# Residual mixture-of-experts feed-forward block with a gated shared expert

A Trainium2 kernel in raw Bass, and a series of changes to it. Each change is traced through the code, then its result is given.

The kernel adds to `x` a gated sum of eight SwiGLU experts and a shared expert, in nine passes of eight units each, a unit being one 128-wide slice of F and one half of the batch. Operands are split into a high and a low FP32R part, so nearly every product is three matmuls that accumulate in one PSUM bank; the last unit's down projection runs in plain FP32 and is merged with the transposed result. The tensor engine runs gate and up matmuls two units ahead of the `down` matmuls, the scalar engine applies SiLU and makes high parts, the vector engine multiplies and makes the hidden low parts, and gpsimd prepares the next expert's low parts and scaled tokens. Weights are double-buffered in `w_raw`, `w_hi` and `w_lo`, and the gate, up and hidden banks alternate between two. All order between engines and DMA queues comes from counting semaphores with explicit `wait_ge` lines.

## The reference

~~~python
import numpy as np
import jax
import jax.numpy as jnp
def _softmax(x, axis=-1):
    return jax.nn.softmax(x, axis=axis)
def _gelu(x):
    return jax.nn.gelu(x, approximate=True)
def _silu(x):
    return jax.nn.silu(x)
def _sigmoid(x):
    return jax.nn.sigmoid(x)
def _layernorm(x, axis=-1, eps=1e-05):
    m = jnp.mean(x, axis=axis, keepdims=True)
    v = jnp.var(x, axis=axis, keepdims=True)
    return (x - m) / jnp.sqrt(v + eps)
def _scatter_add(tgt, idx, src, axis=0):
    return tgt.at[idx].add(src)
def _segment_sum(src, seg, n):
    return jax.ops.segment_sum(src, seg, n)
kernel_name = 'mk_cond_resid_d1_seqx_r8_4de8da'
def setup_inputs(seed: int=0):
    np.random.seed(seed)
    _w = jnp.asarray
    def _rec_inputs():
        import jax
        import jax.numpy as jnp
        _rk = jax.random.key(seed)
        x = -0.0005207 + 1.001 * jax.random.normal(jax.random.fold_in(_rk, 1), (8, 128, 128), jnp.float32)
        _lenS = 128 - jax.random.randint(jax.random.fold_in(_rk, 7), (8,), 0, max(1, 128 // 4) + 1, jnp.int32)
        _lenS2 = 128 - jax.random.randint(jax.random.fold_in(_rk, 8), (8,), 0, max(1, 128 // 4) + 1, jnp.int32)
        fside_Bx8_0 = jax.random.uniform(jax.random.fold_in(_rk, 11), (8, 8), jnp.float32, 0.0, 0.556406)
        condB_sharedgateprob = jax.random.uniform(jax.random.fold_in(_rk, 12), (8,), jnp.float32, 0.0, 0.794948)
        return (x, fside_Bx8_0, condB_sharedgateprob)
    x, fside_Bx8_0, condB_sharedgateprob = _rec_inputs()
    def _L0_cond_setup():
        import jax, jax.numpy as jnp
        import numpy as np
        E, B, S, D, F = (8, 2, 128, 128, 512)
        key = jax.random.key(seed)
        ks = jax.random.split(key, 9)
        sc_d = 1.0 / np.sqrt(D)
        sc_f = 1.0 / np.sqrt(F)
        hidden_states = jax.random.normal(ks[0], (B, S, D), dtype=jnp.float32)
        gating_probs = jax.nn.softmax(jax.random.normal(ks[1], (B, E), dtype=jnp.float32), axis=-1)
        shared_gate_prob = jax.nn.sigmoid(jax.random.normal(ks[2], (B, 1), dtype=jnp.float32))
        Wg = jax.random.normal(ks[3], (E, D, F), dtype=jnp.float32) * sc_d
        Wu = jax.random.normal(ks[4], (E, D, F), dtype=jnp.float32) * sc_d
        Wd = jax.random.normal(ks[5], (E, F, D), dtype=jnp.float32) * sc_f
        Sg = jax.random.normal(ks[6], (D, F), dtype=jnp.float32) * sc_d
        Su = jax.random.normal(ks[7], (D, F), dtype=jnp.float32) * sc_d
        Sd = jax.random.normal(ks[8], (F, D), dtype=jnp.float32) * sc_f
        return {'hidden_states': hidden_states, 'gating_probs': gating_probs, 'shared_gate_prob': shared_gate_prob, 'Wg': Wg, 'Wu': Wu, 'Wd': Wd, 'Sg': Sg, 'Su': Su, 'Sd': Sd}
    _L0_cond_all = _L0_cond_setup()
    _L0_cond_in = {k: v for k, v in _L0_cond_all.items() if k in ('Wg', 'Wu', 'Wd', 'Sg', 'Su', 'Sd')}
    del _L0_cond_all
    return {'x': x, 'fside_Bx8_0': fside_Bx8_0, 'condB_sharedgateprob': condB_sharedgateprob, 'L0_cond_Wg': _L0_cond_in['Wg'], 'L0_cond_Wu': _L0_cond_in['Wu'], 'L0_cond_Wd': _L0_cond_in['Wd'], 'L0_cond_Sg': _L0_cond_in['Sg'], 'L0_cond_Su': _L0_cond_in['Su'], 'L0_cond_Sd': _L0_cond_in['Sd']}
def reference(x, fside_Bx8_0, condB_sharedgateprob, L0_cond_Wg, L0_cond_Wu, L0_cond_Wd, L0_cond_Sg, L0_cond_Su, L0_cond_Sd):
    import jax
    import jax.numpy as jnp
    def _L0_cond_ref(hidden_states, gating_probs, shared_gate_prob, Wg, Wu, Wd, Sg, Su, Sd):
        import jax, jax.numpy as jnp
        import numpy as np
        E, B, S, D, F = (8, 2, 128, 128, 512)
        h = hidden_states
        g = jnp.einsum('bsd,edf->ebsf', h, Wg)
        u = jnp.einsum('bsd,edf->ebsf', h, Wu)
        expert_outs = jnp.einsum('ebsf,efd->ebsd', jax.nn.silu(g) * u, Wd)
        expert_output = jnp.einsum('be,ebsd->bsd', gating_probs, expert_outs)
        shared = jnp.einsum('bsf,fd->bsd', jax.nn.silu(h @ Sg) * (h @ Su), Sd)
        sg = shared_gate_prob[:, :, None]
        return (1.0 - sg) * expert_output + sg * shared
    x = x + _L0_cond_ref(x, fside_Bx8_0, condB_sharedgateprob[:, None], L0_cond_Wg, L0_cond_Wu, L0_cond_Wd, L0_cond_Sg, L0_cond_Su, L0_cond_Sd)
    return x
_drawn_inputs = setup_inputs
def setup_inputs(seed=0):
    import zlib
    import numpy as np
    out = dict(_drawn_inputs(seed))
    spreads = {}
    factors = {}
    for name, (base, spread) in spreads.items():
        noise = np.random.default_rng([zlib.crc32(name.encode()), seed]).standard_normal(out[name].shape)
        drawn = base * np.exp(spread * noise) if base else spread * noise
        out[name] = jnp.asarray(drawn.astype(out[name].dtype))
    for name, factor in factors.items():
        out[name] = (out[name] * factor).astype(out[name].dtype)
    return out
~~~

## The kernel

This version passes the check below.

~~~python
from contextlib import ExitStack
import concourse.bass as bass
from concourse import mybir
FP32 = mybir.dt.float32
FP32R = mybir.dt.float32r
BF16 = mybir.dt.bfloat16
ALU = mybir.AluOpType
ACT = mybir.ActivationFunctionType
P = 128
HALVES = 2
LAG = 2
BANKS = 2
HB = 4
BLK = 32
NAT = [(0, 0), (0, 1), (1, 0), (2, 0)]
GATE, UP, DOWN = range(3)
DMA = 16
WARM_UP = 6
WARM_BETWEEN = 2
def build(nc, x, gates, shared_gate, Wg, Wu, Wd, Sg, Su, Sd, out):
    B, S, D = x.shape
    E, _, F = Wg.shape
    assert S == P and D == P and F % P == 0
    NF = F // P
    UNITS = NF * HALVES
    HBATCH = B // HALVES
    N = HBATCH * S
    NQ = N // P
    PER = P // HBATCH
    HALF_N = N // 2
    HALF_Q = NQ // 2
    MID = (E - 2) // 2
    LAST = (E + 1) * UNITS - 1
    PREPARE = [("slice", 0), ("half", 0)] + [("slice", n) for n in range(1, NF)] + [("half", 1)]
    assert E % 2 == 0 and NF == 4 and UNITS % HB == 0 and UNITS % BANKS == 0 and NQ == 4
    assert LAG == BANKS and HB > LAG and UNITS == LAG + len(PREPARE)
    ctx = ExitStack()
    with ctx:
        def sbuf(name, shape, dtype):
            return ctx.enter_context(nc.sbuf_tensor(name, shape, dtype))
        def sem(name):
            return ctx.enter_context(nc.semaphore(name))
        x_nat = sbuf("x_nat", [P, HALVES, NQ, D], FP32)
        x_t = sbuf("x_t", [P, HALVES, N], FP32)
        x_hi = sbuf("x_hi", [P, HALVES, N], FP32R)
        x_lo = sbuf("x_lo", [P, HALVES, N], FP32R)
        xs = sbuf("xs", [P, HALVES, N], FP32)
        xs_hi = [sbuf(f"xs_hi{i}", [P, HALVES, N], FP32R) for i in range(2)]
        xs_lo = [sbuf(f"xs_lo{i}", [P, HALVES, N], FP32R) for i in range(2)]
        w_raw = [sbuf(f"w_raw{i}", [P, 3, NF, P], FP32) for i in range(2)]
        w_hi = [sbuf(f"w_hi{i}", [P, 3, NF, P], FP32R) for i in range(2)]
        w_lo = [sbuf(f"w_lo{i}", [P, 3, NF, P], FP32R) for i in range(2)]
        silu = [sbuf(f"silu{i}", [P, N], FP32) for i in range(BANKS)]
        h_hi = [sbuf(f"h_hi{i}", [P, N], FP32R) for i in range(HB)]
        h_lo = [sbuf(f"h_lo{i}", [P, N], FP32R) for i in range(HB)]
        h_last = sbuf("h_last", [P, N], FP32)
        gates_sb = sbuf("gates_sb", [P, B, E], FP32)
        sg_sb = sbuf("sg_sb", [P, B], FP32)
        not_sg = sbuf("not_sg", [P, B], FP32)
        coef = sbuf("coef", [P, E, B], FP32)
        ident = sbuf("ident", [P, P], FP32)
        zeros = sbuf("zeros", [P, N], BF16)
        table = sbuf("table", [P, 1], FP32)
        base_t = sbuf("base_t", [P, HALVES, N], FP32)
        y_t = sbuf("y_t", [P, HALVES, N], FP32)
        y_blk = sbuf("y_blk", [P, N], FP32)
        out_sb = sbuf("out_sb", [P, NQ, D], FP32)
        def banks(name, n):
            return [ctx.enter_context(nc.psum_tensor(f"{name}{i}", [P, N], FP32)) for i in range(n)]
        y_ps = banks("y_ps", HALVES)
        g_ps = banks("g_ps", BANKS)
        u_ps = banks("u_ps", BANKS)
        h_ps = banks("h_ps", BANKS)
        first_ps = [y_ps[0], h_ps[0]]
        nat_ps = [g_ps[1], u_ps[0], y_ps[0]]
        x_loaded = [sem(f"x_loaded{h}") for h in range(HALVES)]
        sg_loaded = sem("sg_loaded")
        gates_loaded = sem("gates_loaded")
        first_w_loaded = [sem(f"first_w_loaded{k}") for k in range(3)]
        w_loaded = [sem(f"w_loaded{i}") for i in range(2)]
        zeros_set = sem("zeros_set")
        ident_zeroed = sem("ident_zeroed")
        ident_built = sem("ident_built")
        one_minus = sem("one_minus")
        coef_ready = sem("coef_ready")
        x_transposed = sem("x_transposed")
        x_hi_done = sem("x_hi_done")
        x_lo_done = sem("x_lo_done")
        x_t_done = sem("x_t_done")
        first_act_hi = sem("first_act_hi")
        first_dve_hi = sem("first_dve_hi")
        first_dve_lo = sem("first_dve_lo")
        first_pool_lo = sem("first_pool_lo")
        base_scaled = sem("base_scaled")
        base_done = sem("base_done")
        xs_done = sem("xs_done")
        xs_hi_done = sem("xs_hi_done")
        xs_lo_done = sem("xs_lo_done")
        w_hi_done = sem("w_hi_done")
        w_lo_done = sem("w_lo_done")
        gate_done = sem("gate_done")
        up_done = sem("up_done")
        silu_done = sem("silu_done")
        hidden_done = sem("hidden_done")
        h_hi_done = sem("h_hi_done")
        h_lo_done = sem("h_lo_done")
        down_done = sem("down_done")
        y0_ready = sem("y0_ready")
        y0_turned = sem("y0_turned")
        y1_ready = sem("y1_ready")
        nat_done = sem("nat_done")
        nat_copied = [sem(f"nat_copied{p}") for p in range(3)]
        blocks_stored = [sem(f"blocks_stored{c}") for c in range(P // BLK)]
        out_stored = [sem(f"out_stored{k}") for k in range(2)]
        x_view = x.rearrange("b s d -> (b s) d").rearrange("(h p q) d -> h p q d", h=HALVES, q=NQ)
        out_view = out.rearrange("b s d -> (b s) d").rearrange("(h p q) d -> h p q d", h=HALVES, q=NQ)
        def in_slices(w):
            return w.rearrange("d (n j) -> d n j", j=P)
        def in_rows(w):
            return w.rearrange("(n p) d -> p n d", p=P)
        def f32(t):
            return t.bitcast(FP32)
        def tokens(t):
            return t.rearrange("p (q b r) -> p q b r", q=NQ, b=HBATCH)
        def by_batch(c):
            return c.unsqueeze(1).unsqueeze(3).to_broadcast([P, NQ, HBATCH, PER])
        block = ctx.enter_context(nc.Block())
        @block.sync
        def _(sp):
            sp.dma_start(w_raw[0][:, GATE, :, :], in_slices(Sg)).then_inc(first_w_loaded[GATE], DMA)
            sp.dma_start(w_raw[0][:, UP, :, :], in_slices(Su)).then_inc(first_w_loaded[UP], DMA)
            sp.dma_start(x_nat[:, 1, :, :], x_view[1]).then_inc(x_loaded[1], DMA)
            sp.dma_start(w_raw[0][:, DOWN, :, :], in_rows(Sd)).then_inc(first_w_loaded[DOWN], DMA)
            def load_expert(r, buf):
                sp.dma_start(w_raw[buf][:, GATE, :, :], in_slices(Wg[r])).then_inc(w_loaded[buf], DMA)
                sp.dma_start(w_raw[buf][:, UP, :, :], in_slices(Wu[r])).then_inc(w_loaded[buf], DMA)
                sp.dma_start(w_raw[buf][:, DOWN, :, :], in_rows(Wd[r])).then_inc(w_loaded[buf], DMA)
            load_expert(0, 1)
            sp.wait_ge(first_act_hi, 2)
            sp.wait_ge(first_dve_hi, 3)
            sp.wait_ge(first_dve_lo, 1)
            sp.wait_ge(first_pool_lo, 5)
            load_expert(1, 0)
            with sp.Fori(0, E // 2 - 1) as i:
                sp.wait_ge(w_lo_done, 2 * NF * i + NF)
                load_expert(2 * i + 2, 1)
                sp.wait_ge(w_lo_done, 2 * NF * i + 2 * NF)
                load_expert(2 * i + 3, 0)
            sp.wait_ge(y0_turned, 1)
            for c in range(P // BLK):
                to = out_view[0][:, :, c * BLK:(c + 1) * BLK].rearrange("(s j) q d -> j q s d", j=BLK)
                sp.dma_start(to, y_blk[c * BLK:(c + 1) * BLK, :].rearrange("j (q s d) -> j q s d", q=NQ, d=BLK))\
                  .then_inc(blocks_stored[c], DMA)
            sp.wait_ge(nat_copied[0], 1)
            sp.dma_start(out_view[1][:, 0:HALF_Q, :], out_sb[:, 0:HALF_Q, :]).then_inc(out_stored[0], DMA)
            for c in range(P // BLK):
                sp.wait_ge(blocks_stored[c], DMA)
            sp.wait_ge(out_stored[0], DMA)
            sp.wait_ge(out_stored[1], DMA)
        @block.gpsimd
        def _(pool):
            pool.memset(ident[:, :], 0.0).then_inc(ident_zeroed, 1)
            pool.wait_ge(ident_zeroed, 1)
            pool.affine_select(out=ident[:, :], in_=ident[:, :], compare_op=ALU.not_equal, fill=1.0,
                               base=0, pattern=[[-1, P]], channel_multiplier=1).then_inc(ident_built, 1)
            pool.dma_start(sg_sb[:, :], shared_gate.partition_broadcast(P)).then_inc(sg_loaded, DMA)
            pool.dma_start(gates_sb[:, :, :], gates.partition_broadcast(P)).then_inc(gates_loaded, DMA)
            def first_lo(k, n, m):
                pool.tensor_tensor(w_lo[0][:, k, n:m, :], w_raw[0][:, k, n:m, :],
                                   f32(w_hi[0][:, k, n:m, :]), ALU.subtract).then_inc(first_pool_lo, 1)
            pool.wait_ge(first_act_hi, 1)
            first_lo(GATE, 2, 4)
            pool.wait_ge(first_act_hi, 2)
            first_lo(UP, 0, 2)
            pool.wait_ge(first_dve_hi, 2)
            first_lo(UP, 2, 4)
            pool.wait_ge(first_dve_hi, 3)
            first_lo(DOWN, 0, 1)
            first_lo(DOWN, 1, 4)
            def whole_tokens(h):
                pool.wait_ge(x_hi_done, h + 2)
                pool.wait_ge(x_lo_done, h + 2)
                pool.tensor_tensor(x_t[:, h, :], f32(x_hi[:, h, :]), f32(x_lo[:, h, :]), ALU.add)\
                    .then_inc(x_t_done, 1)
            def prepare(e, buf, halves_before, slices_before, first=False):
                for h in range(HALVES):
                    if first:
                        whole_tokens(h)
                        pool.wait_ge(x_t_done, h + 1)
                    else:
                        pool.wait_ge(xs_hi_done, halves_before - HALVES + h + 1)
                        pool.wait_ge(xs_lo_done, halves_before - HALVES + h + 1)
                    c = coef[:, e - 1, h * HBATCH:(h + 1) * HBATCH]
                    pool.tensor_tensor(tokens(xs[:, h, :]), tokens(x_t[:, h, :]), by_batch(c), ALU.mult)\
                        .then_inc(xs_done, 1)
                def slice_lo(n):
                    pool.wait_ge(w_hi_done, slices_before + n + 1)
                    pool.tensor_tensor(w_lo[buf][:, :, n, :], w_raw[buf][:, :, n, :],
                                       f32(w_hi[buf][:, :, n, :]), ALU.subtract).then_inc(w_lo_done, 1)
                def half_lo(h):
                    pool.wait_ge(xs_hi_done, halves_before + h + 1)
                    pool.tensor_tensor(xs_lo[buf][:, h, :], xs[:, h, :], f32(xs_hi[buf][:, h, :]),
                                       ALU.subtract).then_inc(xs_lo_done, 1)
                for kind, n in PREPARE:
                    (slice_lo if kind == "slice" else half_lo)(n)
            pool.wait_ge(coef_ready, 1)
            prepare(1, 1, 0, 0, first=True)
            with pool.Fori(0, E // 2 - 1) as i:
                for q in range(2):
                    prepare(2 * i + 2 + q, q, 2 * HALVES * i + HALVES * (q + 1),
                            2 * NF * i + NF * (q + 1))
            prepare(E, 0, HALVES * (E - 1), NF * (E - 1))
            for h in range(HALVES):
                pool.wait_ge(base_scaled, h + 1)
                pool.tensor_tensor(base_t[:, h, :], base_t[:, h, :], x_t[:, h, :], ALU.add)\
                    .then_inc(base_done, 1)
        @block.scalar
        def _(act):
            act.dma_start(x_nat[:, 0, :, :], x_view[0]).then_inc(x_loaded[0], DMA)
            act.wait_ge(zeros_set, 1)
            act.activation(table[:, :], zeros[:, 0:1], ACT.Silu)
            def first_hi(k, n, m):
                act.wait_ge(first_w_loaded[k], DMA)
                act.activation(w_hi[0][:, k, n:m, :], w_raw[0][:, k, n:m, :], ACT.Copy)\
                   .then_inc(first_act_hi, 1)
            for i in range(2):
                act.wait_ge(x_transposed, i + 1)
                act.activation(x_hi[:, 0, i * HALF_N:(i + 1) * HALF_N], first_ps[i][:, 0:HALF_N], ACT.Copy)\
                   .then_inc(x_hi_done, 1)
            first_hi(GATE, 2, 4)
            first_hi(UP, 0, 2)
            def second_x_hi():
                act.wait_ge(x_transposed, 3)
                act.activation(x_hi[:, 1, :], y_ps[1][:, :], ACT.Copy).then_inc(x_hi_done, 1)
            def xs_hi_half(h, buf, halves_before):
                act.wait_ge(xs_done, halves_before + h + 1)
                act.activation(xs_hi[buf][:, h, :], xs[:, h, :], ACT.Copy).then_inc(xs_hi_done, 1)
            def w_hi_slice(n, buf, loads):
                act.wait_ge(w_loaded[buf], 3 * DMA * loads)
                act.activation(w_hi[buf][:, :, n, :], w_raw[buf][:, :, n, :], ACT.Copy)\
                   .then_inc(w_hi_done, 1)
            def silu_of(n, k):
                act.wait_ge(gate_done, n + 1)
                act.activation(silu[k % BANKS][:, :], g_ps[k % BANKS][:, :], ACT.Silu)\
                   .then_inc(silu_done, 1)
            def hidden_hi(n, k):
                act.wait_ge(hidden_done, n + 1)
                act.activation(h_hi[k % HB][:, :], h_ps[k % BANKS][:, :], ACT.Copy)\
                   .then_inc(h_hi_done, 1)
            def split_next(k, buf, halves_before, loads):
                kind, n = PREPARE[k - LAG]
                if kind == "slice":
                    w_hi_slice(n, buf, loads)
                else:
                    xs_hi_half(n, buf, halves_before)
            def routed_units(base, nxt):
                for k in range(UNITS):
                    silu_of(base + k, k)
                    if nxt is not None and k == LAG:
                        act.wait_ge(down_done, base)
                    if nxt is not None and k >= LAG:
                        split_next(k, *nxt)
                    if nxt is not None or k < UNITS - 1:
                        hidden_hi(base + k, k)
            for k in range(BANKS):
                silu_of(k, k)
            hidden_hi(0, 0)
            second_x_hi()
            hidden_hi(1, 1)
            for k in range(BANKS, UNITS):
                silu_of(k, k)
                split_next(k, 1, 0, 1)
                hidden_hi(k, k)
            with act.Fori(0, E // 2 - 1) as i:
                base = 2 * UNITS * i + UNITS
                routed_units(base, (0, 2 * HALVES * i + HALVES, i + 1))
                routed_units(base + UNITS, (1, 2 * HALVES * i + 2 * HALVES, i + 2))
            routed_units((E - 1) * UNITS, (0, (E - 1) * HALVES, E // 2))
            routed_units(E * UNITS, None)
            act.wait_ge(nat_done, 1)
            act.activation(out_sb[:, 0:HALF_Q, :],
                           nat_ps[0][:, 0:HALF_N].rearrange("p (q d) -> p q d", q=HALF_Q), ACT.Copy)\
               .then_inc(nat_copied[0], 1)
            act.wait_ge(nat_done, 3)
            act.activation(out_sb[:, NQ - 1, :], nat_ps[2][:, 0:D], ACT.Copy).then_inc(nat_copied[2], 1)
            act.wait_ge(nat_copied[1], 1)
            act.wait_ge(nat_copied[2], 1)
            act.dma_start(out_view[1][:, HALF_Q:NQ, :], out_sb[:, HALF_Q:NQ, :]).then_inc(out_stored[1], DMA)
        @block.vector
        def _(dve):
            dve.memset(zeros[:, :], 0.0).then_inc(zeros_set, 1)
            def first_hi(k, n, m):
                dve.tensor_copy(w_hi[0][:, k, n:m, :], w_raw[0][:, k, n:m, :]).then_inc(first_dve_hi, 1)
            dve.wait_ge(first_w_loaded[GATE], DMA)
            first_hi(GATE, 0, 2)
            dve.wait_ge(first_dve_hi, 1)
            dve.tensor_tensor(w_lo[0][:, GATE, 0:2, :], w_raw[0][:, GATE, 0:2, :],
                              f32(w_hi[0][:, GATE, 0:2, :]), ALU.subtract).then_inc(first_dve_lo, 1)
            for i in range(2):
                cols = slice(i * HALF_N, (i + 1) * HALF_N)
                dve.wait_ge(x_hi_done, i + 1)
                dve.tensor_tensor(x_lo[:, 0, cols], first_ps[i][:, 0:HALF_N], f32(x_hi[:, 0, cols]),
                                  ALU.subtract).then_inc(x_lo_done, 1)
            dve.wait_ge(first_w_loaded[UP], DMA)
            first_hi(UP, 2, 4)
            dve.wait_ge(first_w_loaded[DOWN], DMA)
            first_hi(DOWN, 0, 4)
            def hidden(n, k, first=False, to=None):
                dve.wait_ge(silu_done, n + 1)
                dve.wait_ge(up_done, n + 1)
                if not first:
                    dve.wait_ge(h_lo_done, n - BANKS + 1)
                dve.tensor_tensor((to or h_ps[k % BANKS])[:, :], silu[k % BANKS][:, :], u_ps[k % BANKS][:, :],
                                  ALU.mult).then_inc(hidden_done, 1)
            def hidden_lo(n, k):
                dve.wait_ge(h_hi_done, n + 1)
                dve.tensor_tensor(h_lo[k % HB][:, :], h_ps[k % BANKS][:, :], f32(h_hi[k % HB][:, :]),
                                  ALU.subtract).then_inc(h_lo_done, 1)
            def scale_base(h):
                dve.wait_ge(down_done, NF * (h + 1))
                c = sg_sb[:, h * HBATCH:(h + 1) * HBATCH]
                dve.tensor_tensor(tokens(base_t[:, h, :]), tokens(y_ps[h][:, :]), by_batch(c), ALU.mult)\
                   .then_inc(base_scaled, 1)
            hidden(0, 0, first=True)
            hidden(1, 1, first=True)
            hidden_lo(0, 0)
            dve.wait_ge(x_hi_done, 3)
            dve.tensor_tensor(x_lo[:, 1, :], y_ps[1][:, :], f32(x_hi[:, 1, :]), ALU.subtract)\
               .then_inc(x_lo_done, 1)
            dve.wait_ge(sg_loaded, DMA)
            dve.tensor_scalar(not_sg[:, :], sg_sb[:, :], -1.0, 1.0, ALU.mult, ALU.add)\
               .then_inc(one_minus, 1)
            dve.wait_ge(gates_loaded, DMA)
            dve.wait_ge(one_minus, 1)
            dve.tensor_tensor(coef[:, :, :].rearrange("p e b -> p b e"), gates_sb[:, :, :],
                              not_sg[:, :].unsqueeze(2).to_broadcast([P, B, E]), ALU.mult)\
               .then_inc(coef_ready, 1)
            for k in range(2, UNITS):
                hidden(k, k)
                hidden_lo(k - 1, k - 1)
            for k in range(UNITS):
                hidden(UNITS + k, k)
                hidden_lo(UNITS + k - 1, (k - 1) % UNITS)
                if k == 0:
                    scale_base(0)
                if k == 3:
                    scale_base(1)
            with dve.Fori(2, E) as e:
                for k in range(UNITS):
                    hidden(UNITS * e + k, k)
                    hidden_lo(UNITS * e + k - 1, (k - 1) % UNITS)
            for k in range(UNITS - 1):
                hidden(UNITS * E + k, k)
                hidden_lo(UNITS * E + k - 1, (k - 1) % UNITS)
                if k == NF + 1:
                    dve.wait_ge(down_done, LAST + 1 - NF)
                    dve.wait_ge(base_done, 1)
                    dve.tensor_tensor(y_t[:, 0, :], y_ps[0][:, :], base_t[:, 0, :], ALU.add)\
                       .then_inc(y0_ready, 1)
                if k == NF + 2:
                    dve.wait_ge(y0_ready, 1)
                    dve.transpose(y_blk[:, :], y_t[:, 0, :]).then_inc(y0_turned, 1)
            hidden_lo(LAST - 1, UNITS - 2)
            hidden(LAST, UNITS - 1, to=h_last)
            dve.wait_ge(down_done, LAST)
            dve.wait_ge(base_done, 2)
            for i in range(2):
                cols = slice(i * HALF_N, (i + 1) * HALF_N)
                dve.tensor_tensor(y_t[:, 1, cols], y_ps[1][:, cols], base_t[:, 1, cols], ALU.add)\
                   .then_inc(y1_ready, 1)
            dve.wait_ge(nat_done, 2)
            dve.tensor_copy(out_sb[:, HALF_Q, :], nat_ps[1][:, 0:D]).then_inc(nat_copied[1], 1)
        @block.tensor
        def _(pe):
            def warm(n):
                for _ in range(n):
                    pe.matmul(u_ps[1][:, :], zeros[:, 0:P], zeros[:, :], start=True, stop=True)
            pe.wait_ge(zeros_set, 1)
            warm(WARM_UP)
            pe.wait_ge(ident_built, 1)
            def down(n, k, buf, begin=False):
                f, h = k % NF, k // NF
                hi, lo = w_hi[buf][:, DOWN, f, :], w_lo[buf][:, DOWN, f, :]
                pe.wait_ge(h_hi_done, n + 1)
                pe.matmul(y_ps[h][:, :], lo, h_hi[k % HB][:, :], start=begin, stop=False,
                          skip_group_check=True)
                pe.matmul(y_ps[h][:, :], hi, h_hi[k % HB][:, :], start=False, stop=False,
                          skip_group_check=True)
                pe.wait_ge(h_lo_done, n + 1)
                pe.matmul(y_ps[h][:, :], hi, h_lo[k % HB][:, :], start=False,
                          stop=f == NF - 1, skip_group_check=True)\
                  .then_inc(down_done, 1)
            pe.wait_ge(x_loaded[0], DMA)
            for i in range(2):
                for q in range(HALF_Q):
                    last = pe.transpose(first_ps[i][:, q * P:(q + 1) * P], x_nat[:, 0, i * HALF_Q + q, :],
                                        ident[:, :])
                last.then_inc(x_transposed, 1)
            warm(WARM_BETWEEN)
            pe.wait_ge(first_dve_hi, 1)
            for i in range(2):
                cols = slice(i * HALF_N, (i + 1) * HALF_N)
                pe.wait_ge(x_hi_done, i + 1)
                for f in range(BANKS):
                    pe.matmul(g_ps[f][:, cols], w_hi[0][:, GATE, f, :], x_hi[:, 0, cols], start=i == 0,
                              stop=False, skip_group_check=True)
            pe.wait_ge(first_dve_lo, 1)
            for f in range(BANKS):
                pe.matmul(g_ps[f][:, :], w_lo[0][:, GATE, f, :], x_hi[:, 0, :], start=False, stop=False,
                          skip_group_check=True)
            pe.wait_ge(x_lo_done, 2)
            for f in range(BANKS):
                pe.matmul(g_ps[f][:, :], w_hi[0][:, GATE, f, :], x_lo[:, 0, :], start=False, stop=True,
                          skip_group_check=True).then_inc(gate_done, 1)
            pe.wait_ge(first_act_hi, 2)
            for f in range(BANKS):
                pe.matmul(u_ps[f][:, :], w_hi[0][:, UP, f, :], x_hi[:, 0, :], start=True, stop=False,
                          skip_group_check=True)
            for f in range(BANKS):
                pe.matmul(u_ps[f][:, :], w_hi[0][:, UP, f, :], x_lo[:, 0, :], start=False, stop=False,
                          skip_group_check=True)
            pe.wait_ge(first_pool_lo, 2)
            for f in range(BANKS):
                pe.matmul(u_ps[f][:, :], w_lo[0][:, UP, f, :], x_hi[:, 0, :], start=False, stop=True,
                          skip_group_check=True).then_inc(up_done, 1)
            pe.wait_ge(x_loaded[1], DMA)
            for q in range(NQ):
                last = pe.transpose(y_ps[1][:, q * P:(q + 1) * P], x_nat[:, 1, q, :], ident[:, :])
            last.then_inc(x_transposed, 1)
            for k in range(BANKS, UNITS):
                f, h = k % NF, k // NF
                g, u = g_ps[k % BANKS], u_ps[k % BANKS]
                if k == NF:
                    pe.wait_ge(x_hi_done, 3)
                    pe.wait_ge(x_lo_done, 3)
                pe.wait_ge(silu_done, k - BANKS + 1)
                pe.wait_ge(first_act_hi, 1)
                pe.matmul(g[:, :], w_hi[0][:, GATE, f, :], x_hi[:, h, :], start=True, stop=False)
                pe.matmul(g[:, :], w_hi[0][:, GATE, f, :], x_lo[:, h, :], start=False, stop=False)
                pe.wait_ge(first_pool_lo, 1)
                pe.matmul(g[:, :], w_lo[0][:, GATE, f, :], x_hi[:, h, :], start=False, stop=True)\
                  .then_inc(gate_done, 1)
                pe.wait_ge(hidden_done, k - BANKS + 1)
                pe.wait_ge(first_dve_hi, 2)
                pe.matmul(u[:, :], w_hi[0][:, UP, f, :], x_hi[:, h, :], start=True, stop=False)
                pe.matmul(u[:, :], w_hi[0][:, UP, f, :], x_lo[:, h, :], start=False, stop=False)
                pe.wait_ge(first_pool_lo, 3)
                pe.matmul(u[:, :], w_lo[0][:, UP, f, :], x_hi[:, h, :], start=False, stop=True)\
                  .then_inc(up_done, 1)
                pe.wait_ge(first_dve_hi, 3)
                pe.wait_ge(first_pool_lo, 4 if k == BANKS else 5)
                down(k - LAG, k - LAG, 0, begin=(k - LAG) % NF == 0)
            def routed_expert(base, buf, halves_before, slices_before, first=False):
                for k in range(UNITS):
                    f, h = k % NF, k // NF
                    g, u = g_ps[k % BANKS], u_ps[k % BANKS]
                    if h == 0:
                        pe.wait_ge(w_lo_done, slices_before + f + 1)
                    if f == 0:
                        pe.wait_ge(xs_lo_done, halves_before + h + 1)
                    pe.wait_ge(silu_done, base + k - BANKS + 1)
                    hi, lo = w_hi[buf][:, GATE, f, :], w_lo[buf][:, GATE, f, :]
                    pe.matmul(g[:, :], hi, x_hi[:, h, :], start=True, stop=False)
                    pe.matmul(g[:, :], hi, x_lo[:, h, :], start=False, stop=False)
                    pe.matmul(g[:, :], lo, x_hi[:, h, :], start=False, stop=True).then_inc(gate_done, 1)
                    pe.wait_ge(hidden_done, base + k - BANKS + 1)
                    hi, lo = w_hi[buf][:, UP, f, :], w_lo[buf][:, UP, f, :]
                    pe.matmul(u[:, :], hi, xs_hi[buf][:, h, :], start=True, stop=False)
                    pe.matmul(u[:, :], hi, xs_lo[buf][:, h, :], start=False, stop=False)
                    pe.matmul(u[:, :], lo, xs_hi[buf][:, h, :], start=False, stop=True)\
                      .then_inc(up_done, 1)
                    begin = first and k >= LAG and (k - LAG) % NF == 0
                    if begin:
                        pe.wait_ge(base_scaled, (k - LAG) // NF + 1)
                    down(base + k - LAG, (k - LAG) % UNITS, buf if k >= LAG else 1 - buf, begin=begin)
            routed_expert(UNITS, 1, 0, 0, first=True)
            with pe.Fori(0, MID) as i:
                for q in range(2):
                    routed_expert(2 * UNITS * i + UNITS * (q + 2), q,
                                  2 * HALVES * i + HALVES * (q + 1), 2 * NF * i + NF * (q + 1))
            routed_expert(E * UNITS, 0, HALVES * (E - 1), NF * (E - 1))
            down(LAST - 1, UNITS - 2, 0)
            pe.wait_ge(hidden_done, LAST + 1)
            def natural(q):
                bank, at = NAT[q]
                pe.matmul(nat_ps[bank][:, at * D:(at + 1) * D], h_last[:, q * P:(q + 1) * P],
                          w_raw[0][:, DOWN, NF - 1, :], start=at == 0, stop=False, skip_group_check=True)
            def rest(q):
                bank, at = NAT[q]
                return pe.matmul(nat_ps[bank][:, at * D:(at + 1) * D], y_t[:, 1, q * P:(q + 1) * P], ident[:, :],
                                 start=False, stop=True, is_transpose=True, skip_group_check=True)
            natural(0)
            natural(1)
            natural(2)
            pe.wait_ge(y1_ready, 1)
            rest(0)
            rest(1).then_inc(nat_done, 1)
            pe.wait_ge(y0_ready, 1)
            natural(3)
            pe.wait_ge(y1_ready, 2)
            rest(2).then_inc(nat_done, 1)
            rest(3).then_inc(nat_done, 1)
_INS = ["x", "fside_Bx8_0", "condB_sharedgateprob", "L0_cond_Wg", "L0_cond_Wu", "L0_cond_Wd",
        "L0_cond_Sg", "L0_cond_Su", "L0_cond_Sd"]
def kernel(**inputs):
    import numpy as _np
    import concourse.bacc as _bacc
    from concourse import mybir as _mybir
    from concourse.bass_utils import run_bass_kernel_spmd as _run
    nc = _bacc.Bacc("TRN2", target_bir_lowering=False, num_devices=1)
    arrays, args = {}, []
    for name in _INS:
        a = _np.ascontiguousarray(inputs[name])
        arrays[f"in_{name}"] = a
        args.append(nc.dram_tensor(f"in_{name}", a.shape, _mybir.dt.from_np(a.dtype),
                                   kind="ExternalInput").ap())
    shape = arrays["in_x"].shape
    out = nc.dram_tensor("out", shape, _mybir.dt.float32, kind="ExternalOutput").ap()
    build(nc, *args, out)
    r = _run(nc, [arrays], core_ids=[0])
    return r.results[0]["out"]
~~~

## The check

Each version is built for the chip and then run in the instruction-level simulator with its race detector on. The run must end, and the outputs must be finite and agree with the reference within bounds. A version can fail by a data race (a PSUM bank conflict among them), a semaphore race, a deadlock, NaN or inf, wrong values, a read of memory that it has not written, or a refusal by the build. The simulator fills memory that was never written with NaN and refuses most reads of bytes that still belong to an earlier tile.

## Change 1, to the kernel above

~~~diff
--- before.py
+++ after.py
@@ -495,7 +495,6 @@
             pe.wait_ge(y1_ready, 1)
             rest(0)
             rest(1).then_inc(nat_done, 1)
-            pe.wait_ge(y0_ready, 1)
             natural(3)
             pe.wait_ge(y1_ready, 2)
             rest(2).then_inc(nat_done, 1)
~~~

The change removes the tensor engine's wait on `y0_ready` ahead of `natural(3)`, which writes `nat_ps[2]`, the bank of `y_ps[0]`. Two things are to be checked: whether the earlier wait for `y1_ready` at 1 already orders the vector engine's read of `y_ps[0]` before that write, and whether every `down` matmul into `y_ps[0]` and every `scale_base(0)` read of it is finished by then.

The vector engine's last read of `y_ps[0]` is the add under `if k == NF + 1:`, at k = 5, which raises `y0_ready`. At k = 6 of the same loop it executes `dve.wait_ge(y0_ready, 1)` before its transpose, so its own stream goes no further until that add has completed. The two adds that raise `y1_ready` stand after the loop. `y1_ready` at 1 therefore implies `y0_ready` at 1, and the tensor engine passes `pe.wait_ge(y1_ready, 1)` ahead of `rest(0)`, which precedes `natural(3)`.

`y_ps[0]` receives the `down` matmuls of units with k from 0 to 3; the last of them is unit 67. The add waits for `down_done` at `LAST + 1 - NF` = 71 + 1 - 4 = 68, so units 0 to 67 are accumulated before it reads. `scale_base(0)` raised `base_scaled`, which the tensor engine awaited at 1 before the first routed `down` restarted the bank. `natural(3)` thus writes a bank with no read or accumulation outstanding.

Verdict: it passes the check.

Result: the version passed the check.

## Change 2, to the kernel above

~~~diff
--- before.py
+++ after.py
@@ -15,8 +15,7 @@
 NAT = [(0, 0), (0, 1), (1, 0), (2, 0)]
 GATE, UP, DOWN = range(3)
 DMA = 16
-WARM_UP = 6
-WARM_BETWEEN = 2
+WARM_UP = 5
 def build(nc, x, gates, shared_gate, Wg, Wu, Wd, Sg, Su, Sd, out):
     B, S, D = x.shape
     E, _, F = Wg.shape
@@ -127,6 +126,7 @@
         block = ctx.enter_context(nc.Block())
         @block.sync
         def _(sp):
+            sp.dma_start(x_nat[:, 0, :, :], x_view[0]).then_inc(x_loaded[0], DMA)
             sp.dma_start(w_raw[0][:, GATE, :, :], in_slices(Sg)).then_inc(first_w_loaded[GATE], DMA)
             sp.dma_start(w_raw[0][:, UP, :, :], in_slices(Su)).then_inc(first_w_loaded[UP], DMA)
             sp.dma_start(x_nat[:, 1, :, :], x_view[1]).then_inc(x_loaded[1], DMA)
@@ -163,8 +163,6 @@
             pool.wait_ge(ident_zeroed, 1)
             pool.affine_select(out=ident[:, :], in_=ident[:, :], compare_op=ALU.not_equal, fill=1.0,
                                base=0, pattern=[[-1, P]], channel_multiplier=1).then_inc(ident_built, 1)
-            pool.dma_start(sg_sb[:, :], shared_gate.partition_broadcast(P)).then_inc(sg_loaded, DMA)
-            pool.dma_start(gates_sb[:, :, :], gates.partition_broadcast(P)).then_inc(gates_loaded, DMA)
             def first_lo(k, n, m):
                 pool.tensor_tensor(w_lo[0][:, k, n:m, :], w_raw[0][:, k, n:m, :],
                                    f32(w_hi[0][:, k, n:m, :]), ALU.subtract).then_inc(first_pool_lo, 1)
@@ -216,7 +214,6 @@
                     .then_inc(base_done, 1)
         @block.scalar
         def _(act):
-            act.dma_start(x_nat[:, 0, :, :], x_view[0]).then_inc(x_loaded[0], DMA)
             act.wait_ge(zeros_set, 1)
             act.activation(table[:, :], zeros[:, 0:1], ACT.Silu)
             def first_hi(k, n, m):
@@ -372,11 +369,12 @@
             dve.tensor_copy(out_sb[:, HALF_Q, :], nat_ps[1][:, 0:D]).then_inc(nat_copied[1], 1)
         @block.tensor
         def _(pe):
-            def warm(n):
-                for _ in range(n):
-                    pe.matmul(u_ps[1][:, :], zeros[:, 0:P], zeros[:, :], start=True, stop=True)
+            def warm(cols):
+                pe.matmul(u_ps[1][:, 0:cols], zeros[:, 0:P], zeros[:, 0:cols], start=True, stop=True)
             pe.wait_ge(zeros_set, 1)
-            warm(WARM_UP)
+            for _ in range(WARM_UP):
+                warm(N)
+            warm(HALF_N)
             pe.wait_ge(ident_built, 1)
             def down(n, k, buf, begin=False):
                 f, h = k % NF, k // NF
@@ -396,7 +394,7 @@
                     last = pe.transpose(first_ps[i][:, q * P:(q + 1) * P], x_nat[:, 0, i * HALF_Q + q, :],
                                         ident[:, :])
                 last.then_inc(x_transposed, 1)
-            warm(WARM_BETWEEN)
+            warm(HALF_N)
             pe.wait_ge(first_dve_hi, 1)
             for i in range(2):
                 cols = slice(i * HALF_N, (i + 1) * HALF_N)
~~~

The change issues the load of `x_nat[:, 0]` from the sync queue, drops the two `pool.dma_start` lines for `sg_sb` and `gates_sb`, and makes `warm` take a column count. Two things are to be checked: whether the `UP` matmuls on `u_ps[1]` overwrite whatever the narrower `warm` calls leave, and whether `sg_loaded` and `gates_loaded` reach `DMA` for the vector engine's waits.

`warm(N)` writes columns 0:512 of `u_ps[1]` five times and `warm(HALF_N)` writes 0:256 twice. Later in the same stream the f = 1 `UP` matmul into `u_ps[f][:, :]` has `start=True` and overwrites all 512 columns, and the vector engine reads that bank only after `up_done` 2. This place holds.

The deleted `pool.dma_start` lines carried the only increments of `sg_loaded` and `gates_loaded`. `dve.wait_ge(sg_loaded, DMA)` asks for 16 of a count that stays 0. The vector engine parks there with `hidden_done` at 2, `h_lo_done` at 1 and `coef_ready` at 0. Gpsimd stops at `pool.wait_ge(coef_ready, 1)`, so `w_lo_done` stays 0 and the sync loop stops at its first wait, for 4. The scalar engine's `hidden_hi` for unit 2 needs `hidden_done` 3; the tensor engine's `down` for unit 1 needs `h_lo_done` 2.

Every stream now hangs on the vector engine. `sg_sb` and `gates_sb` are also unwritten, but the wait stands before their reads.

Verdict: it deadlocks.

Result: the version deadlocked.

~~~text
DeadlockException: Deadlock detected!
simulate(): machine quiescent with 20 timeline(s) still parked — deadlock:
  core 0 I-133: parked on SemWait { wait: SyncWait { sync_type: semaphore, id: 113, ant_name: Some("coef_ready"), wait_mode: sem_ge_imm, wait_value: Some(1), wait_reg: None }, receive_overhead_ns: 8 }
  core 0 I-1527: parked on SemWait { wait: SyncWait { sync_type: semaphore, id: 128, ant_name: Some("w_lo_done"), wait_mode: sem_ge_reg, wait_value: None, wait_reg: Some("SP_tmp_74") }, receive_overhead_ns: 0 }
  core 0 I-308: parked on SemWait { wait: SyncWait { sync_type: semaphore, id: 132, ant_name: Some("hidden_done"), wait_mode: sem_ge_imm, wait_value: Some(3), wait_reg: None }, receive_overhead_ns: 8 }
[cut]
~~~

## Change 3, to the kernel above

~~~diff
--- before.py
+++ after.py
@@ -127,6 +127,7 @@
         block = ctx.enter_context(nc.Block())
         @block.sync
         def _(sp):
+            sp.dma_start(x_nat[:, 0, :, :], x_view[0]).then_inc(x_loaded[0], DMA)
             sp.dma_start(w_raw[0][:, GATE, :, :], in_slices(Sg)).then_inc(first_w_loaded[GATE], DMA)
             sp.dma_start(w_raw[0][:, UP, :, :], in_slices(Su)).then_inc(first_w_loaded[UP], DMA)
             sp.dma_start(x_nat[:, 1, :, :], x_view[1]).then_inc(x_loaded[1], DMA)
@@ -216,7 +217,6 @@
                     .then_inc(base_done, 1)
         @block.scalar
         def _(act):
-            act.dma_start(x_nat[:, 0, :, :], x_view[0]).then_inc(x_loaded[0], DMA)
             act.wait_ge(zeros_set, 1)
             act.activation(table[:, :], zeros[:, 0:1], ACT.Silu)
             def first_hi(k, n, m):
~~~

The change moves the load of `x_nat[:, 0, :, :]` from the scalar queue to the head of the sync queue. Two things are to be checked: whether `x_loaded[0]` reaches `DMA` only once that load has landed and before the transposes into `first_ps` read it, and whether the sync stream issues the load ahead of any wait that depends on it.

`x_loaded[0]` has one increment, the `.then_inc(x_loaded[0], DMA)` on the moved load, worth 16, and one wait, `pe.wait_ge(x_loaded[0], DMA)`, directly before the transposes into `first_ps`. The Trainium skill, on its page "DMA: Bandwidth & Descriptors", states that a DMA's full 16 means all its data has landed. With a single DMA on this semaphore, 16 cannot be made up from another transfer. The other load into the tensor fills `x_nat[:, 1, :, :]`, different bytes with their own `x_loaded[1]`. The transposes read a landed half.

On the sync queue the load is now the first instruction. Four more loads and the three of `load_expert(0, 1)` follow before the stream's first wait, `sp.wait_ge(first_act_hi, 2)`. That count comes from the scalar engine only after its two `x_transposed` waits, so it depends on this load. Seven DMAs stand between the load and that wait, and the load itself waits for nothing, so the dependence runs one way and the stream proceeds.

Verdict: it passes the check.

Result: the version passed the check.

## Change 4, on top of change 3

~~~diff
--- before.py
+++ after.py
@@ -15,8 +15,7 @@
 NAT = [(0, 0), (0, 1), (1, 0), (2, 0)]
 GATE, UP, DOWN = range(3)
 DMA = 16
-WARM_UP = 6
-WARM_BETWEEN = 2
+WARM_UP = 5
 def build(nc, x, gates, shared_gate, Wg, Wu, Wd, Sg, Su, Sd, out):
     B, S, D = x.shape
     E, _, F = Wg.shape
@@ -136,6 +135,8 @@
                 sp.dma_start(w_raw[buf][:, GATE, :, :], in_slices(Wg[r])).then_inc(w_loaded[buf], DMA)
                 sp.dma_start(w_raw[buf][:, UP, :, :], in_slices(Wu[r])).then_inc(w_loaded[buf], DMA)
                 sp.dma_start(w_raw[buf][:, DOWN, :, :], in_rows(Wd[r])).then_inc(w_loaded[buf], DMA)
+            sp.dma_start(sg_sb[:, :], shared_gate.partition_broadcast(P)).then_inc(sg_loaded, DMA)
+            sp.dma_start(gates_sb[:, :, :], gates.partition_broadcast(P)).then_inc(gates_loaded, DMA)
             load_expert(0, 1)
             sp.wait_ge(first_act_hi, 2)
             sp.wait_ge(first_dve_hi, 3)
@@ -164,8 +165,6 @@
             pool.wait_ge(ident_zeroed, 1)
             pool.affine_select(out=ident[:, :], in_=ident[:, :], compare_op=ALU.not_equal, fill=1.0,
                                base=0, pattern=[[-1, P]], channel_multiplier=1).then_inc(ident_built, 1)
-            pool.dma_start(sg_sb[:, :], shared_gate.partition_broadcast(P)).then_inc(sg_loaded, DMA)
-            pool.dma_start(gates_sb[:, :, :], gates.partition_broadcast(P)).then_inc(gates_loaded, DMA)
             def first_lo(k, n, m):
                 pool.tensor_tensor(w_lo[0][:, k, n:m, :], w_raw[0][:, k, n:m, :],
                                    f32(w_hi[0][:, k, n:m, :]), ALU.subtract).then_inc(first_pool_lo, 1)
@@ -372,11 +371,12 @@
             dve.tensor_copy(out_sb[:, HALF_Q, :], nat_ps[1][:, 0:D]).then_inc(nat_copied[1], 1)
         @block.tensor
         def _(pe):
-            def warm(n):
-                for _ in range(n):
-                    pe.matmul(u_ps[1][:, :], zeros[:, 0:P], zeros[:, :], start=True, stop=True)
+            def warm(cols):
+                pe.matmul(u_ps[1][:, 0:cols], zeros[:, 0:P], zeros[:, 0:cols], start=True, stop=True)
             pe.wait_ge(zeros_set, 1)
-            warm(WARM_UP)
+            for _ in range(WARM_UP):
+                warm(N)
+            warm(HALF_N)
             pe.wait_ge(ident_built, 1)
             def down(n, k, buf, begin=False):
                 f, h = k % NF, k // NF
@@ -396,7 +396,7 @@
                     last = pe.transpose(first_ps[i][:, q * P:(q + 1) * P], x_nat[:, 0, i * HALF_Q + q, :],
                                         ident[:, :])
                 last.then_inc(x_transposed, 1)
-            warm(WARM_BETWEEN)
+            warm(HALF_N)
             pe.wait_ge(first_dve_hi, 1)
             for i in range(2):
                 cols = slice(i * HALF_N, (i + 1) * HALF_N)
~~~

The change moves the loads of `sg_sb` and `gates_sb` from the gpsimd queue to the sync queue and makes `warm` take a column count instead of a repeat count. Two things are to be checked: whether `sg_loaded` and `gates_loaded` each reach `DMA` without a wait that depends on them, and whether the `UP` matmuls overwrite all that `warm` leaves in `u_ps[1]`.

The sync stream now issues, in order, `x_nat[:, 0]`, `Sg`, `Su`, `x_nat[:, 1]`, `Sd`, then `sg_sb` and `gates_sb`, then `load_expert(0, 1)`; its first wait, `sp.wait_ge(first_act_hi, 2)`, comes after all of them. `sg_loaded` and `gates_loaded` each receive one `.then_inc` of 16 from one DMA. The vector engine waits for `sg_loaded` at 16 before `not_sg` and for `gates_loaded` at 16 before `coef`; `scale_base` reads `sg_sb` later in the same stream. Both counts are reached with no wait in front of the loads, and every read follows a full count.

`warm` touches `u_ps[1]` alone: columns 0:512 five times and 0:256 once before the transposes, then 0:256 once after them. The f = 1 `UP` matmul, later on the same engine, writes `u_ps[f][:, :]`, all 512 columns, with `start=True`. Matmuls complete in program order, so it replaces every warm-up value. The first reader, `hidden(1, 1, first=True)`, waits for `up_done` 2, raised by the closing `UP` matmul on that bank.

Verdict: it passes the check.

Result: the version passed the check.

## Change 5, to the kernel above

~~~diff
--- before.py
+++ after.py
@@ -127,6 +127,7 @@
         block = ctx.enter_context(nc.Block())
         @block.sync
         def _(sp):
+            sp.dma_start(x_nat[:, 0, :, :], x_view[0]).then_inc(x_loaded[0], DMA)
             sp.dma_start(w_raw[0][:, GATE, :, :], in_slices(Sg)).then_inc(first_w_loaded[GATE], DMA)
             sp.dma_start(w_raw[0][:, UP, :, :], in_slices(Su)).then_inc(first_w_loaded[UP], DMA)
             sp.dma_start(x_nat[:, 1, :, :], x_view[1]).then_inc(x_loaded[1], DMA)
~~~

The change adds a load of `x_nat[:, 0, :, :]` at the head of the sync queue and keeps the scalar queue's load of the same bytes. Two things are to be checked: whether the two writes to `x_nat[:, 0]` are ordered against each other, and whether `x_loaded[0]` at `DMA` means that every write to those bytes has landed before the transposes read them.

The sync stream's first instruction and the scalar stream's first instruction are both `dma_start(x_nat[:, 0, :, :], x_view[0])`. Each writes the same 4 × 128 FP32 values, 2 KiB, in each of 128 partitions, and no wait stands before either. The Trainium skill, on its page "DMA: Bandwidth & Descriptors", names the completion semaphore as the ordering an author has between DMAs. Neither load waits for the other's 16, so two writes to `x_nat[:, 0]` are in flight unordered. This is a write-write race. Both carry the same values, so the overlap alone would leave a chip's final bytes right.

`x_loaded[0]` now collects 16 from each load, 32 in total, while `pe.wait_ge(x_loaded[0], DMA)` asks for 16. Eight engines of one load and the same eight of the other make 16 with the remaining partitions not landed, so the transposes can read stale bytes, a real fault on a chip. The write overlap is met first: both loads head their queues, and the transposes start only after 16 completions.

Verdict: it fails with a data race.

Result: the version failed with a data race.

~~~text
RaceCondition: Single-core race (core 0)
WRITE(x_nat) without proper synchronization with prior op WRITE(x_nat) that updates x_loaded0 to 16, but this WRITE only waited on x_loaded0 >= 0. Both are SDMA packets (numbered per (queue, engine) ring, over the whole run, in the order their producers registered them): prior is packets on HWDGE queue of SP (qSPDynamicHW) engines 0,1,2,3,4,5,6,7,8,9,10,11,12,13,14,15 (#0 on engine 0); current is packets on HWDGE queue of Activation (qActDynamicHW) engines 0,1,2,3,4,5,6,7,8,9,10,11,12,13,14,15 (#0 on engine 0): different DMA queues, and nothing but a waited semaphore orders packets across queu [cut]
[cut]
~~~
